# A change to a kernel

A Trainium2 kernel in raw Bass. Each change is traced through the code before it is run; then its result is given, and at the end why.

## The inputs

From the reference program:

~~~python
kernel_name = 'mk_gnn_resnorm_d4_gnn_r8_2075d3'
~~~

The reference program's inputs, by name, type and shape:

~~~text
x: float32 [12500, 32]
src: int32 [212500]
dst: int32 [212500]
edge_attr_32: float32 [212500, 32]
edge_weight: float32 [212500]
L0_gnn_weight: float32 [32, 32]
L1_gnn_W1: float32 [64, 32]
L1_gnn_b1: float32 [32]
L1_gnn_gamma1: float32 [32]
L1_gnn_beta1: float32 [32]
L1_gnn_W2: float32 [32, 32]
L1_gnn_b2: float32 [32]
L1_gnn_gamma2: float32 [32]
L1_gnn_beta2: float32 [32]
L2_gnn_W1: float32 [32, 64]
L2_gnn_b1: float32 [64]
L2_gnn_W2: float32 [64, 32]
L2_gnn_b2: float32 [32]
L3_gnn_lin0_w: float32 [32, 32]
L3_gnn_lin0_b: float32 [32]
L3_gnn_en1_w: float32 [128, 32]
L3_gnn_en1_b: float32 [128]
L3_gnn_en2_w: float32 [1024, 128]
L3_gnn_en2_b: float32 [1024]
L3_gnn_conv_bias: float32 [32]
L3_gnn_gru_wih: float32 [96, 32]
L3_gnn_gru_whh: float32 [96, 32]
L3_gnn_gru_bih: float32 [96]
L3_gnn_gru_bhh: float32 [96]
~~~

## The kernel

This version passes the check below. Parts that the changes do not touch are left out, as marked.

~~~python
from contextlib import ExitStack
import numpy as np
import concourse.bass as bass
from concourse import mybir
ALU = mybir.AluOpType
ACT = mybir.ActivationFunctionType
AX = mybir.AxisListType.X
F32 = mybir.dt.float32
BF16 = mybir.dt.bfloat16
I32 = mybir.dt.int32
P = 128
N = 12500
D = 32
E = 212500
NB = 100
LO = N // NB
CHUNK = 4096
CC = CHUNK // P
NCH = -(-E // CHUNK)
EP = NCH * CHUNK
COLS = EP // P
G = 16
NG = -(-((E + NB * (P - 1)) // P) // G)
NG += NG % 2
TILES = NG * G
SPARE = (EP - E + P - 1) // P
TT = TILES + SPARE
PAIRS = TILES
PG = PAIRS // G
TG = -(-E // (P * G))
DT = TG * G
RB = 13
assert PAIRS == (E // P + NB - 1 + G) // G * G and DT * P == EP and TG % RB == 0 and TG % 2 == 0
SR = 4
DR = 2 + D
EH = 128
# ... lines 37 to 43 stand in the diff
def build(nc, a, out):
    top = ExitStack()
    def dram(name, shape, dt=F32):
        return nc.dram_tensor(name, shape, dt).ap()
    class Phase(ExitStack):
        def __init__(self, tag):
            super().__init__()
            self.tag, self.sems = tag, []
        def sb(self, name, shape, dt=F32):
            return self.enter_context(nc.sbuf_tensor(f"{self.tag}_{name}", shape, dt))
        def ps(self, name, shape, dt=F32):
            return self.enter_context(nc.psum_tensor(f"{self.tag}_{name}", shape, dt))
        def sem(self, name):
            s = self.enter_context(nc.semaphore(f"{self.tag}_{name}"))
            self.sems.append(s)
            return s
        def end(self):
            with nc.Block() as block:
                @block.gpsimd
                def _(pool):
                    for s in self.sems:
                        pool.dma_reset(range(s.num, s.num + 1))
                        pool.sem_clear(s)
    src_bucket = dram("src_bucket", [EP], BF16)
    dst_bucket = dram("dst_bucket", [EP], BF16)
    src_lo = dram("src_lo", [EP])
    dst_place = dram("dst_place", [EP])
    by_src = dram("by_src", [P, TT, SR])
    by_dst = dram("by_dst", [P, TILES, DR])
    dst_meta = dram("dst_meta", [P, TILES, 2])
    pair_lo = dram("pair_lo", [P, PAIRS])
    hid_t = dram("hid_t", [P, TILES * P])
    edge_h1 = dram("edge_h1", [P, TILES * D])
    edge_h2 = dram("edge_h2", [P, TILES * D])
    table = dram("table", [N + 1, D])
    wide_table = dram("wide_table", [N + 1, 2 * D])
    def nodes(t):
        return t[0:N, :].rearrange("(l b) f -> l b f", b=NB)
    with top:
        def sb(name, shape, dt=F32):
            return top.enter_context(nc.sbuf_tensor(name, shape, dt))
        ident = sb("ident", [P, P])
        ones = sb("ones", [P, P])
        ones_b = sb("ones_b", [P, 1], BF16)
        iota_lo = sb("iota_lo", [P, LO])
        iota_b16 = sb("iota_b16", [P, P], BF16)
        iota_p = sb("iota_p", [P, 1])
        before = sb("before", [P, P])
        band = sb("band", [P, 2 * P - P // 8])
        turn16 = sb("turn16", [P, P // 8])
        same_f = sb("same_f", [P, P])
        eps_t = sb("eps_t", [P, 1])
        X = sb("X", [LO, W])
        acc_room = sb("acc_room", [LO, W + (G - 1) * D])
        ACC = acc_room[:, 0:W]
        deg = sb("deg", [LO, NB])
        start_s = sb("start_s", [P, 1])
        start_d = sb("start_d", [P, 1])
        off_s = sb("off_s", [1, TILES], I32)
        off_d = sb("off_d", [1, TILES], I32)
        with Phase('const') as ph:
            ramp = ph.sb("ramp", [P, P])
            filled, made, done = ph.sem("filled"), ph.sem("made"), ph.sem("done")
            x_in = ph.sem("x_in")
            with nc.Block() as block:
# ... lines 109 to 135 left out
                def _(dve):
# ... lines 137 to 139 left out
                    dve.memset(acc_room[:, :], 0.0)
# ... lines 141 to 150 left out
        with Phase('keys') as ph:
            node = [ph.sb(f"node{k}", [P, COLS], I32) for k in range(2)]
            nf = ph.sb("nf", [P, COLS])
            qi = ph.sb("qi", [P, COLS], I32)
# ... lines 155 to 209 left out
            HG = 16
# ... lines 211 to 217 left out
            with nc.Block() as block:
# ... lines 219 to 249 left out
                def _(pe):
                    with pe.Fori(0, HN // 2) as i:
                        for s in range(2):
                            pe.wait_ge(hits, i * 2 + (s + 1))
                            pe.wait_ge(summed, i * 2 + (s + 1))
                            for t in range(HG):
                                first, last = t == 0, t == HG - 1
                                pe.matmul(p_deg[s][0:LO, 0:NB], hit_lo[s][:, t, :], hit_b[1][s][:, t, :],
                                          start=first, stop=last)
# ... lines 259 to 264 left out
            tiles_i = ph.sb("tiles_i", [NB, 2], I32)
# ... lines 266 to 268 left out
            first_i = ph.sb("first_i", [P, 1], I32)
# ... lines 270 to 330 left out
        def order(other, bucket_d, lo_d, recs, R, start, cols_of, blank_from):
# ... lines 332 to 334 left out
            EARLY, PIECE = 8, 512
            with Phase('order_' + other) as ph:
# ... lines 337 to 340 left out
                pos = ph.sb("pos", [P, CC], I32)
                row = ph.sb("row", [P, CC], I32)
# ... lines 343 to 346 left out
                idx = [ph.sb(f"idx{s}", [P, CC], I32) for s in range(2)]
                rec = [ph.sb(f"rec{s}", [P, CC, R]) for s in range(2)]
                far = [ph.sb(f"far{s}", [P, CC], I32) for s in range(2)]
# ... lines 350 to 363 left out
                with nc.Block() as block:
# ... lines 365 to 388 left out
                    def _(dve):
# ... lines 390 to 392 left out
                        dve.memset(empty[:, :, 0:1].bitcast(I32), N)
# ... lines 394 to 439 left out
                    def _(act):
                        with act.Fori(0, NCH // 2) as i:
                            for s in range(2):
                                act.wait_ge(rec_in[s], i * 48 + 48)
                                ins = act.copy(rec[s][:, :, 0].bitcast(I32), far[s][:, :])
# ... lines 445 to 448 left out
                    def _(pool):
                        rows = recs.rearrange("p t r -> (p t) r")
                        def send(i, s, first=False):
# ... lines 452 to 455 left out
                            for t in range(CC):
                                pool.indirect_dma_start(rows, bass.IndirectOffsetOnAxis(ap=idx[s][:, t:t + 1], axis=0),
                                                        rec[s][:, t, :], None).then_inc(sent[s], 16)
                                if t == EARLY - 1 and not first:
# ... lines 460 to 476 left out
        slot_d = sb("slot_d", [1, PAIRS], I32)
        block_at = sb("block_at", [1, TG], I32)
# ... lines 479 to 630 left out
        class EdgeNetwork:
# ... lines 632 to 652 left out
            def fetch(self, sp, i, s):
                g = i * 2 + s
                sp.wait_ge(self.parted, g + 1)
                sp.sem_inc(self.fetched, 1)
                sp.dma_start(self.rec[s][:, :, :], by_dst[:, bass.ds(g * G, G), :]).then_inc(self.rec_in[s], 16)
# ... lines 658 to 703 left out
        assert PG % HB == 0 and (PG - TG) // HB == 1 and LAG < RB
        def sum_rows(tag, tab, acc):
            with Phase(tag) as ph:
                mt = [ph.sb(f"mt{s}", [P, G, 2]) for s in range(RB)]
# ... lines 708 to 712 left out
                rows_in = [ph.sem(f"rows_in{s}") for s in range(RB)]
# ... lines 714 to 717 left out
                with nc.Block() as block:
                    @block.sync
                    def _(sp):
                        def fetch(i, s):
                            sp.dma_start(mt[s][:, :, :], dst_meta[:, bass.ds((i * RB + s) * G, G), :]).then_inc(meta_in[s], 16)
                        for s in range(RB):
                            fetch(0, s)
                        with sp.Fori(0, TG // RB - 1) as i:
                            for s in range(RB):
                                sp.wait_ge(rows_in[s], i * (16 * G) + 16 * G)
                                sp.sem_inc(landed, 1)
                                fetch(i + 1, s)
                        for s in range(RB):
                            sp.wait_ge(rows_in[s], TG // RB * (16 * G))
                            sp.sem_inc(landed, 1)
                    @block.scalar
                    def _(act):
                        def fetch(i, s):
                            act.dma_start(lo[s][:, :], pair_lo[:, bass.ds((i * HB + s) * G, G)]).then_inc(lo_in[s], 16)
                        for s in range(HB):
                            fetch(0, s)
                        with act.Fori(0, PG // HB - 1) as i:
                            for s in range(HB):
                                act.wait_ge(hits, i * HB + (s + 1))
                                act.sem_inc(begun, 1)
                                fetch(i + 1, s)
                    @block.gpsimd
                    def _(pool):
                        with pool.Fori(0, TG // RB) as i:
                            for s in range(RB):
# ... lines 748 to 750 left out
                                for j in range(G):
                                    pool.indirect_dma_start(
                                        rows[:, s * G + j, :], None, tab[:, :],
                                        bass.IndirectOffsetOnAxis(ap=mt[s][:, j, 0:1].bitcast(I32), axis=0)).then_inc(rows_in[s], 16)
# ... lines 755 to 768 left out
                    def _(pe):
                        def group(i, s, tiles):
                            g = i * HB + s
                            pe.load(row_regs, off_d[0:1, bass.ds(g * G, G)])
                            pe.load(slot_regs, slot_d[0:1, bass.ds(g * G, G)])
                            pe.wait_ge(hits, g + 1)
                            pe.wait_ge(landed, tiles)
                            for j in range(G):
                                at = pe.snap(row_regs[j], min_val=0, max_val=W - D)
                                of = pe.snap(slot_regs[j], min_val=0, max_val=(RB * G - 1) * D)
                                ins = pe.matmul(p_acc[0:LO, bass.ds(at, D)], hit[s][:, j, :], slots[:, bass.ds(of, D)],
                                                start=False, stop=True, skip_group_check=True)
                            ins.then_inc(summed, 1)
                        pe.sem_inc(summed, RB - LAG)
                        pe.wait_ge(cleared, 1)
                        with pe.Fori(0, TG // HB) as i:
                            for s in range(HB):
                                group(i, s, i * HB + (s + 1))
                        with pe.Fori(TG // HB, PG // HB) as i:
                            for s in range(HB):
                                group(i, s, TG)
                ph.end()
        with Phase("l0") as ph:
            SETS, SPAN = NBUF, 2 * NBUF
            TURNS = NG // SPAN
            FIND = 2
            net = EdgeNetwork(ph)
            mt = [ph.sb(f"mt{r}", [P, G, SR]) for r in range(SETS)]
            xg = [ph.sb(f"xg{r}", [P, G, D]) for r in range(SETS)]
            hit = [ph.sb(f"hit{r}", [P, G, LO]) for r in range(SETS)]
            window = ph.sb("window", [1, TILES], I32)
# ... lines 800 to 802 left out
            rows_in = [ph.sem(f"rows_in{r}") for r in range(SETS)]
            hits, summed, added, cleared, windowed, blanked, begun = (ph.sem(n) for n in (
                "hits", "summed", "added", "cleared", "windowed", "blanked", "begun"))
            with nc.Block() as block:
                @block.sync
                def _(sp):
                    def fetch(g, r):
                        sp.dma_start(mt[r][:, :, :], by_src[:, bass.ds(g * G, G), :]).then_inc(meta_in[r], 16)
                    def step(i, n, again=True, next_to=True):
                        if again:
                            sp.wait_ge(hits, i * SPAN + (n + 1))
                            sp.sem_inc(begun, 1)
                            sp.wait_ge(rows_in[n % SETS], i * (32 * G) + (n // SETS + 1) * (16 * G))
                            sp.sem_inc(begun, 1)
                            fetch(i * SPAN + (n + SETS), n % SETS)
                        if next_to:
                            net.fetch(sp, i * NBUF + (n + 1) // 2, (n + 1) % 2)
                        net.store(sp, i * NBUF + n // 2, n % 2)
                    net.start_sp(sp)
                    for r in range(SETS):
                        fetch(r, r)
                    net.fetch(sp, 0, 0)
# ... lines 825 to 845 left out
                def _(pool):
                    with pool.Fori(0, NG // SETS) as i:
                        for r in range(SETS):
# ... lines 849 to 851 left out
                            for j in range(G):
                                pool.indirect_dma_start(
                                    xg[r][:, j, :], None, table[:, :],
                                    bass.IndirectOffsetOnAxis(ap=mt[r][:, j, 0:1].bitcast(I32), axis=0)).then_inc(rows_in[r], 16)
                @block.vector
                def _(dve):
                    def find(i, n):
# ... lines 859 to 861 left out
                        for j in range(G):
                            ins = dve.tensor_scalar(hit[r][:, j, :], iota_lo[:, :], mt[r][:, j, 1:2],
                                                    mt[r][:, j, 2:3], ALU.is_equal, ALU.mult)
                        ins.then_inc(hits, 1)
                    def add(i, n):
# ... lines 867 to 869 left out
                        to = acc_room[0:LO, bass.ds(at, GD)]
# ... lines 871 to 894 left out
                def _(pe):
                    def step(i, n):
# ... lines 897 to 900 left out
                        pe.wait_ge(rows_in[r], i * (32 * G) + (n // SETS + 1) * (16 * G))
# ... lines 902 to 914 left out
        with Phase("pairs") as ph:
# ... lines 916 to 937 left out
            with nc.Block() as block:
# ... lines 939 to 945 left out
                def _(pool):
# ... lines 947 to 950 left out
                    pool.iota(block_at[:, :], [[0, TG // RB], [G, RB]], base=0, channel_multiplier=0).then_inc(made, 1)
                @block.vector
                def _(dve):
# ... lines 954 to 957 left out
                    for n in range(1, TG // RB):
# ... lines 959 to 986 left out
                def _(pe):
# ... lines 988 to 997 left out
                    for d in range(PB):
# ... lines 999 to 1001 left out
                        for k, c in enumerate(of):
                            first, last = k == 0, k == len(of) - 1
                            seen = here[:, 2 * d + k, 0:width(d)]
                            pe.matmul(p_a[d // 4][:, at], place_t[:, c * P:(c + 1) * P], seen, start=first, stop=last)
                            ins = pe.matmul(p_b[d // 4][0:1, at], slot[:, c:c + 1], seen, start=first, stop=last)
# ... lines 1007 to 1028 left out
        with Phase("l1a") as ph:
            SETS, SPAN = NBUF, 2 * NBUF
            TURNS = NG // SPAN
            mt = [ph.sb(f"mt{r}", [P, G, SR]) for r in range(SETS)]
# ... lines 1033 to 1040 left out
            rows_in = [ph.sem(f"rows_in{r}") for r in range(SETS)]
# ... lines 1042 to 1044 left out
            PARTS = G // 4
            AHEAD_F = SETS - 1
            with nc.Block() as block:
                @block.sync
                def _(sp):
                    def fetch(g, r):
                        sp.dma_start(mt[r][:, :, :], by_src[:, bass.ds(g * G, G), :]).then_inc(meta_in[r], 16)
                    for r in range(SETS):
                        fetch(r, r)
                    with sp.Fori(0, NG // SETS - 1) as i:
                        for r in range(SETS):
                            sp.wait_ge(hits, i * SETS + (r + 1))
                            sp.wait_ge(rows_in[r], i * (16 * G) + 16 * G)
                            sp.sem_inc(begun, 1)
                            fetch(i * SETS + (SETS + r), r)
                @block.gpsimd
                def _(pool):
                    pool.sem_inc(ready, SETS)
                    with pool.Fori(0, NG // SETS) as i:
                        for r in range(SETS):
# ... lines 1065 to 1067 left out
                            for j in range(G):
                                pool.indirect_dma_start(
                                    xg[r][:, j * D:(j + 1) * D], None, table[:, :],
                                    bass.IndirectOffsetOnAxis(ap=mt[r][:, j, 0:1].bitcast(I32), axis=0)).then_inc(rows_in[r], 16)
                @block.scalar
                def _(act):
                    def copies(g):
                        for k in range(PARTS):
                            act.wait_ge(turned, (g + SETS) * PARTS + (k + 1))
                            act.wait_ge(near, g * PARTS + (k + 1))
# ... lines 1078 to 1094 left out
                def _(pe):
                    pe.sem_inc(near, 2)
                    pe.sem_inc(turned, SETS * PARTS)
                    with pe.Fori(0, TURNS) as i:
                        for n in range(SPAN):
# ... lines 1100 to 1104 left out
                            def turn(k):
                                pe.wait_ge(copied, g * PARTS + (k + 1))
# ... lines 1107 to 1111 left out
                            for k in range(PARTS):
                                if k + 1 < PARTS:
                                    turn(k + 1)
                                pe.wait_ge(copied, g * PARTS + (k + 3))
# ... lines 1116 to 1122 left out
                def _(dve):
                    def find(g, i, r):
                        dve.wait_ge(meta_in[r], i * 16 + 16)
                        dve.wait_ge(turned, (g + 1) * PARTS)
                        for j in range(G):
                            ins = dve.tensor_scalar(hit[r][:, j, :], iota_lo[:, :], mt[r][:, j, 1:2], None, ALU.is_equal)
                        ins.then_inc(hits, 1)
                    def join(g, i, r, s, kept):
                        dve.wait_ge(near, g * PARTS + (PARTS + 2))
                        dve.wait_ge(rows_in[r], i * (16 * G) + 16 * G)
# ... lines 1133 to 1151 left out
                    last = TURNS - 1
                    for n in range(SPAN):
                        ahead = n + AHEAD_F
                        if ahead < SPAN:
                            find(last * SPAN + ahead, last * 2 + ahead // SETS, ahead % SETS)
                        join(last * SPAN + n, last * 2 + n // SETS, n % SETS, n % 2, last * (SPAN // 2 * 16) + (n // 2 * 16 + 16))
# ... lines 1158 to 1212 left out
        with Phase("l1b") as ph:
            RING, TURNS = 4, NG // 4
            LAST = NG - 4 * TURNS
            mt = [ph.sb(f"mt{r}", [P, G, SR]) for r in range(RING)]
# ... lines 1217 to 1227 left out
            with nc.Block() as block:
                @block.sync
                def _(sp):
                    def fetch(i, r):
                        g = i * 4 + r
                        sp.wait_ge(turned, g + 1)
                        sp.wait_ge(masked, g + 1)
                        sp.sem_inc(begun, 1)
                        sp.dma_start(h[r][:, :], edge_h1[:, bass.ds(g * GD, GD)]).then_inc(in_[r], 16)
                        sp.dma_start(mt[r][:, :, :], by_src[:, bass.ds(g * G, G), :]).then_inc(in_[r], 16)
                    with sp.Fori(0, TURNS) as i:
                        for r in range(RING):
                            fetch(i, r)
                    for r in range(LAST):
                        fetch(TURNS, r)
# ... lines 1243 to 1294 left out
                def _(dve):
                    def mask(i, r):
                        dve.wait_ge(in_[r], i * 32 + 32)
                        dve.tensor_scalar(real[r % 2][:, :], mt[r][:, :, 1], 0.0, None, ALU.is_ge).then_inc(masked, 1)
# ... lines 1299 to 1352 left out
        with Phase("l1c") as ph:
            SETS = NBUF
            mt = [ph.sb(f"mt{r}", [P, G, SR]) for r in range(SETS)]
# ... lines 1356 to 1360 left out
            with nc.Block() as block:
                @block.sync
                def _(sp):
                    with sp.Fori(0, NG // SETS) as i:
                        for r in range(SETS):
# ... lines 1366 to 1369 left out
                            sp.dma_start(mt[r][:, :, :], by_src[:, bass.ds(g * G, G), :]).then_inc(in_[r], 16)
# ... lines 1371 to 1377 left out
                def _(dve):
                    wide, spread = [P, G, D], [P, G, LO]
                    dve.memset(p_acc[:, :], 0.0).then_inc(cleared, 1)
                    with dve.Fori(0, NG // SETS) as i:
                        for r in range(SETS):
# ... lines 1383 to 1385 left out
                            dve.tensor_tensor(hit[r][:, :, :], iota_lo[:, None, :].broadcast_to(spread),
                                              mt[r][:, :, 1:2].broadcast_to(spread), ALU.is_equal).then_inc(hits, 1)
# ... lines 1388 to 1547 left out
                if q >= 1:
                    pe.wait_ge(self.c_ok, q)
                pe.transpose(self.p_t[:, 0:LO], V[:, q * P:(q + 1) * P], ident[0:LO, 0:LO]).then_inc(self.t_ok, 1)
            def copy(self, act, q):
                act.wait_ge(self.t_ok, q + 1)
                act.copy(STATE[:, 4 * q:4 * q + 4, 0:D], f3(V)[:, 4 * q:4 * q + 4, :])
                act.copy(state_t[:, q * LO:(q + 1) * LO], self.p_t[:, 0:LO]).then_inc(self.c_ok, 1)
            def times(self, pe, q):
                pe.wait_ge(self.c_ok, q + 1)
                if q >= 1:
                    pe.wait_ge(self.taken, q)
                pe.matmul(self.p_b[0:LO, 0:P], state_t[:, q * LO:(q + 1) * LO], en2b[:, :],
                          start=True, stop=True).then_inc(self.b_ok, 1)
            def take(self, dve, q):
                dve.wait_ge(self.b_ok, q + 1)
                dve.tensor_copy(STATE[:, 4 * q:4 * q + 4, D:2 * D],
                                self.p_b[0:LO, 0:P].rearrange("l (b f) -> l b f", f=D)).then_inc(self.taken, 1)
            def store(self, sp):
                rows = wide_table[0:N, :].rearrange("(l b) f -> l b f", b=NB)
                for q in range(Q):
                    sp.wait_ge(self.taken, q + 1)
                    sp.dma_start(rows[:, 4 * q:4 * q + 4, :], STATE[:, 4 * q:4 * q + 4, :]).then_inc(self.stored, 16)
                sp.wait_ge(self.stored, 16 * Q)
        with Phase("l3s") as ph:
            products = StateProducts(ph)
            with nc.Block() as block:
                @block.sync
                def _(sp):
                    products.store(sp)
                @block.tensor
                def _(pe):
                    products.turn(pe, 0)
                    for q in range(Q):
                        if q + 1 < Q:
                            products.turn(pe, q + 1)
                        products.times(pe, q)
                @block.scalar
                def _(act):
                    for q in range(Q):
                        products.copy(act, q)
                @block.vector
                def _(dve):
                    for q in range(Q):
                        products.take(dve, q)
                    for _ in range(PLACE):
                        dve.drain()
            ph.end()
        with nc.Fori(0, STEPS) as step:
            with Phase("l3m") as ph:
                HD = D * D
                OWN = 21
                REST = HD - OWN * D
                RING = 4
                mt = [ph.sb(f"mt{s}", [P, G, 2]) for s in range(2)]
                lo = [ph.sb(f"lo{s}", [P, G]) for s in range(2)]
                hid = [ph.sb(f"hid{s}", [P, G * P]) for s in range(2)]
                xg = [ph.sb(f"xg{s}", [P, G, 3 * D]) for s in range(2)]
                apart = [ph.sb(f"apart{s}", [P, G, LO]) for s in range(2)]
                prod = [ph.sb(f"prod{r}", [P, D, D + 1]) for r in range(RING)]
                rest = [ph.sb(f"rest{r}", [P, REST]) for r in range(RING)]
                p_w = [ph.ps(f"p_w{s}", [P, HD]) for s in range(2)]
                p_sum = [ph.ps(f"p_sum{s}", [P, G * D]) for s in range(2)]
# ... lines 1610 to 1621 stand in the diff
                    return t.rearrange("p (o i) -> p o i", i=D)
                def state_of(s, j, n):
                    return xg[s][:, j, None, 0:D].broadcast_to([P, n, D])
                with nc.Block() as block:
                    @block.sync
# ... lines 1627 to 1633 stand in the diff
                            sp.wait_ge(summed, g * G + 1)
                            sp.sem_inc(begun, 1)
                            sp.dma_start(lo[s][:, :], pair_lo[:, bass.ds(g * G, G)]).then_inc(lo_in[s], 16)
                        def fetch_hid(g, s):
                            sp.wait_ge(mats, g * G + G)
                            sp.sem_inc(begun, 1)
                            sp.dma_start(hid[s][:, :], hid_t[:, bass.ds(g * (G * P), G * P)]).then_inc(hid_in[s], 16)
                        fetch(0, 0, first=True)
                        fetch_hid(0, 0)
                        fetch(1, 1, first=True)
                        fetch_lo(0, 0)
                        fetch_hid(1, 1)
# ... lines 1646 to 1654 stand in the diff
                                fetch_lo(i * 2 + s, s)
                    @block.gpsimd
                    def _(pool):
                        def gather(i, s, j):
                            g = i * 2 + s
                            if j == 0:
                                pool.wait_ge(meta_in[s], i * 16 + 16)
                            if j % (G // PARTS) == 0:
                                pool.wait_ge(joined, g * PARTS + (j // (G // PARTS) + 1))
# ... lines 1664 to 1694 stand in the diff
                            g = i * 2 + s
                            if j == 0:
                                act.wait_ge(lo_in[s], i * 16 + 16)
                            act.wait_ge(summed, g * G + (j + 1))
                            act.activation(apart[s][:, j, :], iota_lo[:, :], ACT.Abs, scale=-1.0,
                                           bias=lo[s][:, j:j + 1]).then_inc(distances, 1)
                            if j % 4 == 3:
                                act.wait_ge(distances, g * G + (j + 1))
                                quarter = apart[s][:, j - 3:j + 1, :]
                                act.activation(quarter, quarter, ACT.Relu, scale=-1.0, bias=ones[:, 0:1]).then_inc(hits, 1)
                        def copy(i, s, j):
                            t = (i * 2 + s) * G + j
                            act.wait_ge(mats, t + (MATS + 1))
                            act.wait_ge(pooled, t + 1)
                            act.sem_inc(begun, 1)
                            act.wait_ge(msgs, t + 1)
                            act.copy(rest[j % RING][:, :], p_w[j % 2][:, OWN * D:HD]).then_inc(copied, 1)
                        def clear(g, s):
                            act.wait_ge(added, g + 1)
# ... lines 1714 to 1721 stand in the diff
                            act.wait_ge(msgs, g * G + ((q + 1) * n + MSGS))
                            at = act.snap(ring_regs[s], min_val=0, max_val=(RB - 1) * G)
                            act.copy(msg[:, bass.ds(at + q * n, n), :],
                                     xg[s][:, q * n:(q + 1) * n, 2 * D:3 * D]).then_inc(joined, 1)
                        def group(i, s, first=False):
                            g = i * 2 + s
                            act.load([ring_regs[s]], block_at[0:1, bass.ds(g, 1)])
                            for j in range(G):
                                copy(i, s, j)
                                bias(i, s, j)
                                distance(i, s, j)
                                if j == 0 and not first:
                                    keep(g - 1, 1 - s, 2)
                                elif j == 4 and not first:
                                    keep(g - 1, 1 - s, 3)
                                elif j == 8:
                                    keep(g, s, 0)
                                elif j == 12:
                                    keep(g, s, 1)
                                elif j == 13:
                                    clear(g, s)
                        act.sem_inc(joined, JOINED)
                        group(0, 0, first=True)
                        group(0, 1)
                        with act.Fori(1, TG // 2) as i:
                            group(i, 0)
                            group(i, 1)
                        keep(TG - 1, 1, 2)
                        keep(TG - 1, 1, 3)
                        with act.Fori(TG // 2, PG // 2) as i:
                            for s in range(2):
                                clear(i * 2 + s, s)
                                for j in range(G):
                                    distance(i, s, j)
                    @block.tensor
                    def _(pe):
                        def matrices(i, s, j):
                            t = (i * 2 + s) * G + j
                            pe.wait_ge(used, t + 1)
                            for c in range(2):
                                ins = pe.matmul(p_w[j % 2][:, c * 512:(c + 1) * 512], hid[s][:, j * P:(j + 1) * P],
                                                en2[:, c * 512:(c + 1) * 512], start=True, stop=True)
                            ins.then_inc(mats, 1)
                        def sum_up(i, s, j, tail=False):
                            g = i * 2 + s
                            if j == 0:
                                pe.load(slot_regs, slot_d[0:1, bass.ds(g * G, G)])
                                pe.load(row_regs, window_d[0:1, bass.ds(g * G, G)])
                                pe.wait_ge(hits, g * 4 + 4)
                                pe.wait_ge(joined, (TG * PARTS if tail else g * PARTS + PARTS) + JOINED)
                                pe.wait_ge(cleared, g + 1)
                            at = pe.snap(row_regs[j], min_val=0, max_val=(G - 1) * D)
                            of = pe.snap(slot_regs[j], min_val=0, max_val=(RB * G - 1) * D)
                            pe.matmul(p_sum[s][0:LO, bass.ds(at, D)], apart[s][:, j, :], slots[:, bass.ds(of, D)],
                                      start=False, stop=True, skip_group_check=True).then_inc(summed, 1)
                        def group(i, s, older=True, newer=True):
                            pe.wait_ge(hid_in[s], i * 16 + 16)
                            for j in range(G):
                                matrices(i, s, j)
                                if j >= LATER:
                                    if newer:
                                        sum_up(i + (s - 1), 1 - s, j - LATER)
                                elif older:
                                    sum_up(i - 1, s, G - LATER + j)
                        pe.sem_inc(summed, SUMMED)
                        pe.sem_inc(mats, MATS)
                        group(0, 0, older=False, newer=False)
                        group(0, 1, older=False)
                        with pe.Fori(1, TG // 2) as i:
                            group(i, 0)
                            group(i, 1)
                        for j in range(G - LATER, G):
                            sum_up(TG // 2 - 1, 0, j)
                        for j in range(G):
                            sum_up(TG // 2 - 1, 1, j)
                        with pe.Fori(TG // 2, PG // 2) as i:
                            for s in range(2):
                                for j in range(G):
                                    sum_up(i, s, j, tail=True)
                    @block.vector
                    def _(dve):
                        def add(g, s):
                            at = dve.snap(add_regs[0], min_val=0, max_val=W - D)
                            to = acc_room[0:LO, bass.ds(at, G * D)]
                            dve.wait_ge(summed, g * G + (G + SUMMED))
                            dve.wait_ge(added, g + ADDED)
                            dve.tensor_tensor(to, to, p_sum[s][0:LO, :], ALU.add).then_inc(added, 1)
                        def reduce(g, s, j):
                            t = g * G + j
                            dve.wait_ge(used, t + (USED + 1))
                            dve.wait_ge(pooled, t + (POOLED + 1))
                            dve.wait_ge(biased, t + 1)
                            dve.tensor_reduce(xg[s][:, j, 2 * D:3 * D], prod[j % RING][:, :, :], AX,
                                              ALU.add).then_inc(msgs, 1)
                        def group(i, s, first=False, adds=True):
# ... lines 1817 to 1824 stand in the diff
                                                  state_of(s, j, D // 2), ALU.mult)
                                dve.wait_ge(copied, g * G + (j + 1))
                                dve.tensor_tensor(prod[j % RING][:, D // 2:OWN, 0:D], o_i(p_w[j % 2][:, 512:OWN * D]),
                                                  state_of(s, j, OWN - D // 2), ALU.mult).then_inc(used, 1)
                                if adds and j == 10:
                                    add(g - 2, s)
                                if j >= LATE:
# ... lines 1832 to 1841 stand in the diff
                            group(i, 0)
                            group(i, 1)
                        for j in range(G - LATE, G):
                            reduce(TG - 1, 1, j)
                        with dve.Fori(TG // 2 - 1, PG // 2) as i:
                            for s in range(2):
                                dve.load([add_regs[0]], off_d[0:1, bass.ds((i * 2 + s) * G, 1)])
                                add(i * 2 + s, s)
                ph.end()
            with Phase("l3g") as ph:
                products = StateProducts(ph)
                m_t = [ph.sb(f"m_t{s}", [P, LO]) for s in range(2)]
                gate = [ph.sb(f"gate{s}", [LO, 2 * P]) for s in range(2)]
                new = [ph.sb(f"new{s}", [LO, 4, D]) for s in range(2)]
                diff = [ph.sb(f"diff{s}", [LO, 4, D]) for s in range(2)]
                p_t = [ph.ps(f"p_t{s}", [P, 512]) for s in range(2)]
                p_g = [ph.ps(f"p_g{s}", [P, 512]) for s in range(2)]
                t_ok, m_ok, g_ok, s_ok, n_in, n_ok, h_ok = (ph.sem(n) for n in (
                    "t_ok", "m_ok", "g_ok", "s_ok", "n_in", "n_ok", "h_ok"))
                def part(q, k):
                    return p_g[q % 2][0:LO, k * P:(k + 1) * P].rearrange("l (b f) -> l b f", b=4)
                with nc.Block() as block:
                    @block.sync
                    def _(sp):
                        products.store(sp)
                    @block.tensor
                    def _(pe):
                        for n in range(Q + 4):
                            if n < Q:
                                if n >= 2:
                                    pe.wait_ge(m_ok, n - 1)
                                pe.transpose(p_t[n % 2][:, 0:LO], ACC[:, n * P:(n + 1) * P],
                                             ident[0:LO, 0:LO]).then_inc(t_ok, 1)
                            if 1 <= n <= Q:
                                q = n - 1
                                if q >= 2:
                                    pe.wait_ge(n_in, q - 1)
                                to = p_g[q % 2][0:LO, :]
                                pe.matmul(to, ones[0:2, 0:LO], gbias[:, :], start=True, stop=False)
                                h = state_t[:, q * LO:(q + 1) * LO]
                                pe.matmul(to[:, 0:2 * P], h, whh[:, 0:2 * P], start=False, stop=False,
                                          skip_group_check=True)
                                pe.matmul(to[:, 3 * P:4 * P], h, whh[:, 2 * P:3 * P], start=False, stop=False,
                                          skip_group_check=True)
                                pe.wait_ge(m_ok, q + 1)
                                pe.matmul(to, m_t[q % 2][:, :], wih[:, :], start=False, stop=True).then_inc(g_ok, 1)
                            if 3 <= n < Q + 3:
                                pe.wait_ge(h_ok, n - 2)
                                products.turn(pe, n - 3)
                            if n >= 4:
                                products.times(pe, n - 4)
                    @block.scalar
                    def _(act):
                        for n in range(Q + 3):
                            if n < Q:
                                act.wait_ge(t_ok, n + 1)
                                if n >= 2:
                                    act.wait_ge(g_ok, n - 1)
                                act.activation(m_t[n % 2][:, :], p_t[n % 2][:, 0:LO], ACT.Relu,
                                               bias=convb[:, :]).then_inc(m_ok, 1)
                            if 1 <= n <= Q:
                                q = n - 1
# ... lines 1904 to 1980 left out
~~~

## The check

Each version is built for the chip and then run in the instruction-level simulator with its race detector on. The run must end, and the outputs must be finite and agree with the reference within bounds. A version can fail by a data race, a semaphore race, a deadlock, NaN or inf, wrong values, a read of memory that it has not written, or a refusal by the build. The simulator fills memory that was never written with NaN and refuses most reads of bytes that still belong to an earlier tile. The race detector takes semaphore waits and drains, with what follows from them, as order. Queue order serves between TensorE's matmuls and transposes, except in the row-tile case below; on another engine it does not order a compute instruction's write after an earlier compute instruction's read, whatever the distance. It also counts as data races, when nothing orders them, two engines on one PSUM bank and 32-partition quadrant, reads included; two matmuls from different row tiles of one tiling mode into one bank and quadrant; and two Pool instructions in which different Q7 cores both read or both write the same 16 partitions, the cores being counted from each operand's start partition. A wait on an engine's compute instruction covers its earlier compute instructions. Most reads of SBUF or PSUM bytes last written under another tensor's name are refused, padding included.

## Change 1, to the kernel above

~~~diff
--- before.py
+++ after.py
@@ -37,7 +37,7 @@
 HID = 64
 STEPS = 6
 EPS = 1e-5
-PLACE = 91
+PLACE = 90
 W = NB * D
 Q = NB // 4
 GD = G * D
@@ -1610,12 +1610,12 @@
                 meta_in = [ph.sem(f"meta_in{s}") for s in range(2)]
                 lo_in = [ph.sem(f"lo_in{s}") for s in range(2)]
                 hid_in = [ph.sem(f"hid_in{s}") for s in range(2)]
-                rows_in = [ph.sem(f"rows_in{s}") for s in range(2)]
+                rows_in = [[ph.sem(f"rows_in{s}{q}") for q in range(4)] for s in range(2)]
                 distances, hits, mats, used, copied, pooled, msgs, joined, biased, summed, added, cleared, begun = (ph.sem(n) for n in (
                     "distances", "hits", "mats", "used", "copied", "pooled", "msgs", "joined", "biased",
                     "summed", "added", "cleared", "begun"))
                 LATE, LATER = 2, 8
-                EARLY = 4
+                LEAD = 8
                 PARTS = 4
                 MATS, USED, POOLED, MSGS, SUMMED, ADDED, JOINED = 2 * G, 2, RING, RING, 2 * G, 2, 2 * PARTS
                 def o_i(t):
@@ -1627,7 +1627,7 @@
                     def _(sp):
                         def fetch(g, s, first=False):
                             if not first:
-                                sp.wait_ge(joined, g * PARTS + 1)
+                                sp.wait_ge(joined, g * PARTS + 3)
                                 sp.sem_inc(begun, 1)
                             sp.dma_start(mt[s][:, :, :], dst_meta[:, bass.ds(g * G, G), :]).then_inc(meta_in[s], 16)
                         def fetch_lo(g, s):
@@ -1646,9 +1646,9 @@
                         with sp.Fori(1, TG // 2) as i:
                             for s in range(2):
                                 g = i * 2 + s
-                                fetch(g, s)
                                 fetch_lo(i * 2 + (s - 1), 1 - s)
                                 fetch_hid(g, s)
+                                fetch(g, s)
                         fetch_lo(TG - 1, 1)
                         with sp.Fori(TG // 2, PG // 2) as i:
                             for s in range(2):
@@ -1664,31 +1664,29 @@
                                 pool.sem_inc(begun, 1)
                             pool.indirect_dma_start(
                                 xg[s][:, j, 0:2 * D], None, wide_table[:, :],
-                                bass.IndirectOffsetOnAxis(ap=mt[s][:, j, 0:1].bitcast(I32), axis=0)).then_inc(rows_in[s], 16)
+                                bass.IndirectOffsetOnAxis(ap=mt[s][:, j, 0:1].bitcast(I32), axis=0)).then_inc(rows_in[s][j // (G // PARTS)], 16)
                         def times(i, s, j):
                             t = (i * 2 + s) * G + j
+                            if j % (G // PARTS) == 0:
+                                pool.wait_ge(rows_in[s][j // (G // PARTS)], i * (16 * G // PARTS) + 16 * G // PARTS)
                             pool.wait_ge(copied, t + 1)
                             pool.tensor_tensor(prod[j % RING][:, OWN:D, 0:D], o_i(rest[j % RING][:, :]),
                                                state_of(s, j, D - OWN), ALU.mult).then_inc(pooled, 1)
-                        def group(i, s, left=2):
-                            pool.wait_ge(rows_in[s], i * (16 * G) + 16 * G)
+                        def group(i, s, last=False):
                             for j in range(G):
                                 times(i, s, j)
-                                if j + EARLY < G:
-                                    if left >= 1:
-                                        gather(i + s, 1 - s, j + EARLY)
-                                elif left >= 2:
-                                    gather(i + 1, s, j + EARLY - G)
+                                if j + LEAD < G:
+                                    gather(i, s, j + LEAD)
+                                elif not last:
+                                    gather(i + s, 1 - s, j + LEAD - G)
                         pool.sem_inc(pooled, POOLED)
-                        for j in range(G):
+                        for j in range(LEAD):
                             gather(0, 0, j)
-                        for j in range(EARLY):
-                            gather(0, 1, j)
                         with pool.Fori(0, TG // 2 - 1) as i:
                             group(i, 0)
                             group(i, 1)
-                        group(TG // 2 - 1, 0, left=1)
-                        group(TG // 2 - 1, 1, left=0)
+                        group(TG // 2 - 1, 0)
+                        group(TG // 2 - 1, 1, last=True)
                     @block.scalar
                     def _(act):
                         def distance(i, s, j):
@@ -1714,8 +1712,8 @@
                             act.copy(p_sum[s][0:LO, :], none[:, :]).then_inc(cleared, 1)
                         def bias(i, s, j):
                             t = (i * 2 + s) * G + j
-                            if j == 0:
-                                act.wait_ge(rows_in[s], i * (16 * G) + 16 * G)
+                            if j % (G // PARTS) == 0:
+                                act.wait_ge(rows_in[s][j // (G // PARTS)], i * (16 * G // PARTS) + 16 * G // PARTS)
                             act.copy(prod[j % RING][:, :, D:D + 1], xg[s][:, j, D:2 * D, None]).then_inc(biased, 1)
                         def keep(g, s, q):
                             n = G // PARTS
@@ -1817,8 +1815,9 @@
                             g = i * 2 + s
                             if adds:
                                 dve.load([add_regs[0]], off_d[0:1, bass.ds((g - 2) * G, 1)])
-                            dve.wait_ge(rows_in[s], i * (16 * G) + 16 * G)
                             for j in range(G):
+                                if j % (G // PARTS) == 0:
+                                    dve.wait_ge(rows_in[s][j // (G // PARTS)], i * (16 * G // PARTS) + 16 * G // PARTS)
                                 dve.wait_ge(mats, g * G + (j + 1 + MATS))
                                 dve.wait_ge(msgs, g * G + (j + 1))
                                 dve.tensor_tensor(prod[j % RING][:, 0:D // 2, 0:D], o_i(p_w[j % 2][:, 0:512]),
@@ -1832,10 +1831,10 @@
                                     reduce(g, s, j - LATE)
                                 elif not first:
                                     reduce(g - 1, 1 - s, G - LATE + j)
-                        dve.memset(acc_room[:, :], 0.0)
-                        dve.drain().then_inc(used, USED)
+                        dve.sem_inc(used, USED)
                         dve.sem_inc(msgs, MSGS)
                         dve.sem_inc(added, ADDED)
+                        dve.memset(acc_room[:, :], 0.0)
                         group(0, 0, first=True, adds=False)
                         group(0, 1, adds=False)
                         with dve.Fori(1, TG // 2) as i:
~~~

### Trace

1. The hunks, in order.
 - `PLACE` 91 to 90: the number of trailing `dve.drain()` in l3s.
 - `rows_in` becomes 2x4 semaphores. `EARLY = 4` gives way to `LEAD = 8`.
 - SP `fetch` waits `joined >= g*PARTS + 3` instead of `+ 1`.
 - In the SP loop, `fetch` moves behind `fetch_lo` and `fetch_hid`.
 - Pool: each gather increments its quarter's semaphore, `times` waits per quarter, `group` uses a lead of 8, and the prologue gathers 8 rows instead of 20.
 - ACT: `bias` waits per quarter.
 - DVE: the group wait is split per quarter.
 - DVE start: the drain that gave `used` its first 2 becomes `sem_inc`, and the memset of `acc_room` follows the three increments.

2. PLACE. The printed use is a run of drains at the end of the l3s vector block, after `products.take`. One fewer drain removes no wait. Closed.

3. Names and counts. TG = 104, G = 16, PARTS = 4, so G // PARTS = 4. The phase holds 6 + 8 + 13 = 27 semaphores, and `ph.sem` appends each to `self.sems`, so `end()` clears all eight new ones every step. The names `rows_in00` to `rows_in13` are distinct. The `EARLY` in `order` is a local of its own, and no printed line of l3m still uses it.

4. Gather coverage. Prologue: (0,0) rows 0..7. Group (0,0): j=0..7 gathers (0,0) rows 8..15, and j=8..15 gathers `gather(0, 1, 0..7)`. Group (0,1): rows 8..15 of its own, then `gather(1, 0, 0..7)`. The loop runs i = 0..50 and ends with gather(51,0,0..7). Group (51,0) takes its rows 8..15 and (51,1) rows 0..7. The last group takes (51,1) rows 8..15 and stops. Every row is gathered once, in order.

5. Thresholds. Each quarter semaphore gets 4 x 16 = 64 per use of a slot. The wait is `i*(16*G//PARTS) + 16*G//PARTS` = 64i + 64: 64 at i=0, 1664 at i=25, 3328 at i=51. These are full counts, which the Trainium skill's DMA page requires before the data can be taken as landed. Could a later round fill the count early? The next gather into (s,q) waits for `joined` from `keep(g-2, q)`. That keep follows ACT's own `bias` wait, and through `msgs` follows DVE's wait at j=4q. Pool's wait is earlier in its own stream. All three waiters have passed, so no semaphore race arises.

6. Reads of xg. Pool `times` and the DVE products read columns 0:D of row j, and ACT `bias` reads D:2D. Each now waits at j = 0, 4, 8, 12 for the quarter that holds j. Row 8 is covered by quarter 2 (8//4) and row 15 by quarter 3. No row is read ahead of its quarter; the delayed reduces of the previous group read `prod` only.

7. Overwriting xg. Gather g, quarter q waits `joined >= 4g + q + 1`, with 8 preset. For g=2, q=0 that is 9, which is keep(0,0). It waited `msgs >= 4 + 4`, hence reduce(3) of group 0. Each reduce waited `pooled`, `biased` and `used` for its tile, so all readers of columns 0:2D are finished. Reduce writes 2D:3D of group g, quarter q only after DVE waited on that quarter's rows, whose gathers came after keep(g-2,q) read those columns. The removed whole-group wait leaves no gap.

8. Overwriting mt. The gathers of rows 12..15 are now issued inside their own group, at j=4..7. Can `fetch(g)` overwrite `mt[s]` while these indices are still read? Fetch waits 4g + 3: at g=2 that is 11, keep(0,0,2). That keep waits `msgs >= 12 + 4`, so reduce(11). With LATE = 2, reduce(11) is issued in DVE iteration j=13, after the wait at j=12 on `rows_in[0][3]`. ACT also passed its own j=12 wait before running that keep in the next group. The same holds at g=53 (215) and g=103 (415). All 16 index reads are complete. The new `+ 3` closes it.

9. Deadlock through SP. `fetch(g)` now needs ACT at group g-1, j=0, where `keep(g-2,2)` runs after `distance(g-1,0)`. That distance needs `lo` of g-1, so `fetch_lo(g-1)` must be issued first, and the reordering does this. `fetch_lo(g-1)` needs real sums of (g-3)*16 + 1, which is PE in group g-2 at j=8, needing keep(g-3,3) at ACT group g-2, j=4. `fetch_hid(g)` needs all matrices of g-2. Neither needs meta of g. First trip: fetch_lo(1) needs `summed >= 17`, preset 32; fetch_hid(2) needs `mats >= 48`, preset 32 plus 16 from group 0; fetch(2) follows. Last trip: fetch_lo(102), fetch_hid(103), fetch(103), then fetch_lo(103). Meta of group 1 is loaded before the loop.

10. Deadlock through Pool. At group g, j=8 Pool needs meta of g+1, which needs keep(g-1,2) at ACT group g, j=0. ACT reaches it with `copied` for tile 0 only, and its `pooled >= t + 1` with preset 4 asks for tiles of group g-1. Rows 8..11 of group g are issued behind times 0..3, and their `joined` condition is keep(g-2,2) at ACT group g-1, j=0. ACT bias(8) waits on them while Pool needs only copied 0..3. Rows 12..15 are issued behind times 4..7, needing keep(g-2,3) at ACT group g-1, j=4. Every dependency points backwards; no cycle.

11. The DVE start. PE may now run its first two matrices before the memset ends, but it writes `p_w` and reads `hid` and `en2`; nobody but DVE touches `acc_room` in this phase. The preset 2 of `used` meets waits 1 and 2, and wait 3 needs the first real product increment, on one queue. Is the memset ordered before `add`, given that the drain is gone and the Trainium skill warns that DVE's pipeline flush does not make a same-engine read-after-write safe? First `add` is in group 2, j=10. Before it, reduce(0,0,0) waits `used >= 3`, met by a DVE product issued after the memset; under the check that wait covers the memset. The wait carries the order the drain gave.

12. Weighing. Every split wait matches its quarter, the SP order avoids the cycle its stricter threshold could create, and the self-wait on `used` replaces the drain. The riskiest access is the refill of `mt[s]` against the late index reads, closed by `sp.wait_ge(joined, g * PARTS + 3)` together with the j=12 wait. The forecast is a pass.

Verdict before the run: it passes the check (chance of passing: 88 in 100).

### Result

The version passed the check. It also gave the right result on a Trainium2 chip.

## Why change 1 passed

A near version deadlocked:

~~~text
DeadlockException: Deadlock detected!
simulate(): machine quiescent with 42 timeline(s) still parked — deadlock:
  core 0 I-19564: parked on SemWait { wait: SyncWait { sync_type: semaphore, id: 200, ant_name: Some("l3m_joined"), wait_mode: sem_ge_reg, wait_value: None, wait_reg: Some("SP_tmp_19561") }, receive_overhead_ns: 0 }
  core 0 I-19862: parked on SemWait { wait: SyncWait { sync_type: semaphore, id: 203, ant_name: Some("l3m_copied"), wait_mode: sem_ge_reg, wait_value: None, wait_reg: Some("Pool_tmp_19859") }, receive_overhead_ns: 35 }
[cut]
~~~

From that version to this one:

~~~diff
--- before.py
+++ after.py
@@ -1647,7 +1647,7 @@
                             for s in range(2):
                                 g = i * 2 + s
-                                fetch(g, s)
                                 fetch_lo(i * 2 + (s - 1), 1 - s)
                                 fetch_hid(g, s)
+                                fetch(g, s)
                         fetch_lo(TG - 1, 1)
                         with sp.Fori(TG // 2, PG // 2) as i:
~~~

The refill of `mt[s]` could most easily have broken. Rows 12 to 15 are now gathered at j = 4 to 7 of their own group, so `fetch` waits `joined >= g * PARTS + 3`. For g = 2 that is 11: preset 8 plus three keeps, the third being `keep(g - 1, 1 - s, 2)` in ACT's group 1 at j = 0.

There it follows `distance(i, s, j)`, which first waits `lo_in[1] >= 16`, the load made by `fetch_lo(1, 1)`. The stricter wait is therefore safe only if SP issues that load first. The line `fetch(g, s)` after `fetch_lo(...)` and `fetch_hid(g, s)` ensures it.

The near version put `fetch(2, 0)` ahead. SP parks on `l3m_joined`, standing at 10 by the code. ACT has made 17 copies and likely parks on `lo_in[1]`; its entry is not in the printed part. Pool needs 18 for tile 17 and parks on `l3m_copied`. Both printed waits fit this cycle.

In the kernel before change 1 the early `fetch` was safe because `+ 1` asked for 9, met by `keep(g, s, 0)` at j = 8 of group 0, before any need of `lo[1]`. The deciding rule, in-order issue on each engine against semaphore waits, comes from the code, and the message confirms the park.

The trace in hindsight. The forecast was right. Step 9 decided it: `fetch(g)` needs ACT past `distance(g-1,0)`, hence `fetch_lo(g-1)` first. That is exactly the cycle the near version ran into. Step 8 gave the reason for the stricter threshold, recounted as 11, 215 and 415 for g = 2, 53 and 103.



The pass settles, for the check, the doubts on the split `rows_in` counts, Pool's lead of 8 and the memset without its drain. The old `+ 1` threshold with the new gather order was not run.

To carry over. When a prefetch's wait threshold is raised, find the instruction that gives the last increment and everything its engine must pass first; any load it needs from the waiting queue has to be issued before that wait.
